# Overlapping the end of the attention pipeline with the start of the FFN, and moving the first expert's slot transposes earlier (raw Bass, five engines)

A Trainium2 kernel in raw Bass, reviewed for correctness before it was run.

## The reference

~~~python
import numpy as np
import jax
import jax.numpy as jnp
def _softmax(x, axis=-1):
    return jax.nn.softmax(x, axis=axis)
def _gelu(x):
    return jax.nn.gelu(x, approximate=True)
def _silu(x):
    return jax.nn.silu(x)
def _sigmoid(x):
    return jax.nn.sigmoid(x)
def _layernorm(x, axis=-1, eps=1e-05):
    m = jnp.mean(x, axis=axis, keepdims=True)
    v = jnp.var(x, axis=axis, keepdims=True)
    return (x - m) / jnp.sqrt(v + eps)
def _scatter_add(tgt, idx, src, axis=0):
    return tgt.at[idx].add(src)
def _segment_sum(src, seg, n):
    return jax.ops.segment_sum(src, seg, n)
kernel_name = 'mk_xattn_ffn_d1_seqx_r8_e5087b'
def setup_inputs(seed: int=0):
    np.random.seed(seed)
    _w = jnp.asarray
    def _rec_inputs():
        import jax
        import jax.numpy as jnp
        _rk = jax.random.key(seed)
        x = 7.22e-05 + 1 * jax.random.normal(jax.random.fold_in(_rk, 1), (64, 64, 128), jnp.float32)
        _lenS = 64 - jax.random.randint(jax.random.fold_in(_rk, 7), (64,), 0, max(1, 64 // 4) + 1, jnp.int32)
        _lenS2 = 64 - jax.random.randint(jax.random.fold_in(_rk, 8), (64,), 0, max(1, 64 // 4) + 1, jnp.int32)
        _ctx_1024P = jax.random.normal(jax.random.fold_in(_rk, 11), (64, 16, 128), jnp.float32)
        _ctx_1024c = jax.random.dirichlet(jax.random.fold_in(_rk, 511), 0.3 * jnp.ones((16,), jnp.float32), (64, 64))
        _ctx_1024t = jnp.einsum('bsk,bkd->bsd', _ctx_1024c, _ctx_1024P)
        _ctx_1024t = _ctx_1024t * jax.lax.rsqrt(jnp.mean(jnp.square(_ctx_1024t)) + 1e-12) * 0.953939
        ctx_1024 = 4.13588e-05 + 0.999923 * (_ctx_1024t + 0.3 * jax.random.normal(jax.random.fold_in(_rk, 611), (64, 64, 128), jnp.float32))
        _validS = jnp.arange(64)[None, :] < _lenS[:, None]
        _validS2 = jnp.arange(64)[None, :] < _lenS2[:, None]
        _causal = jnp.tril(jnp.ones((64, 64), dtype=bool))
        mask_SxS2_bk0 = jnp.logical_not(jnp.broadcast_to(_validS2[0:1, :], (64, 64)))
        return (x, ctx_1024, mask_SxS2_bk0)
    x, ctx_1024, mask_SxS2_bk0 = _rec_inputs()
    def _L0_xattn_setup():
        import jax, jax.numpy as jnp
        import numpy as np
        B, S, DIM, H = (4, 256, 128, 16)
        HD = DIM // H
        SCALE = HD ** (-0.5)
        def _heads(x):
            b, s, _ = x.shape
            return x.reshape(b, s, H, HD).transpose(0, 2, 1, 3)
        key = jax.random.key(seed)
        ks = jax.random.split(key, 7)
        init = 0.02
        return {'query': jax.random.normal(ks[0], (B, S, DIM), dtype=jnp.float32), 'key': jax.random.normal(ks[1], (B, S, DIM), dtype=jnp.float32), 'value': jax.random.normal(ks[2], (B, S, DIM), dtype=jnp.float32), 'attn_mask': jnp.tril(jnp.ones((S, S), dtype=bool)), 'Wq': jax.random.normal(ks[3], (DIM, DIM), dtype=jnp.float32) * init, 'Wk': jax.random.normal(ks[4], (DIM, DIM), dtype=jnp.float32) * init, 'Wv': jax.random.normal(ks[5], (DIM, DIM), dtype=jnp.float32) * init, 'Wo': jax.random.normal(ks[6], (DIM, DIM), dtype=jnp.float32) * init}
    _L0_xattn_all = _L0_xattn_setup()
    _L0_xattn_in = {k: v for k, v in _L0_xattn_all.items() if k in ('Wq', 'Wk', 'Wv', 'Wo')}
    del _L0_xattn_all
    def _L0_ffn_setup():
        import jax, jax.numpy as jnp
        import numpy as np
        import math
        D_MODEL = 128
        D_FF = 512
        NUM_EXPERTS = 8
        NUM_SHARED = 1
        E_ROUTED = NUM_EXPERTS - NUM_SHARED
        TOP_K = 2
        CAP_FACTOR = 1.25
        B, S = (4, 256)
        T = B * S
        CAPACITY = math.ceil(CAP_FACTOR * T * TOP_K / E_ROUTED)
        SHARED_SCALE = 1.0
        def _layernorm(x, g, b, eps=1e-05):
            mu = jnp.mean(x, axis=-1, keepdims=True)
            var = jnp.mean((x - mu) ** 2, axis=-1, keepdims=True)
            return (x - mu) * jax.lax.rsqrt(var + eps) * g + b
        key = jax.random.key(seed)
        ks = jax.random.split(key, 10)
        s = 0.02
        return {'x': jax.random.normal(ks[0], (B, S, D_MODEL), dtype=jnp.float32), 'ln_g': jnp.ones((D_MODEL,), jnp.float32), 'ln_b': jnp.zeros((D_MODEL,), jnp.float32), 'Wr': jax.random.normal(ks[1], (D_MODEL, E_ROUTED), jnp.float32) * s, 'W1': jax.random.normal(ks[2], (E_ROUTED, D_MODEL, D_FF), jnp.float32) * s, 'W3': jax.random.normal(ks[3], (E_ROUTED, D_MODEL, D_FF), jnp.float32) * s, 'W2': jax.random.normal(ks[4], (E_ROUTED, D_FF, D_MODEL), jnp.float32) * s, 'W1s': jax.random.normal(ks[5], (D_MODEL, D_FF), jnp.float32) * s, 'W3s': jax.random.normal(ks[6], (D_MODEL, D_FF), jnp.float32) * s, 'W2s': jax.random.normal(ks[7], (D_FF, D_MODEL), jnp.float32) * s}
    _L0_ffn_all = _L0_ffn_setup()
    _L0_ffn_in = {k: v for k, v in _L0_ffn_all.items() if k in ('ln_g', 'ln_b', 'Wr', 'W1', 'W3', 'W2', 'W1s', 'W3s', 'W2s')}
    del _L0_ffn_all
    return {'x': x, 'ctx_1024': ctx_1024, 'mask_SxS2_bk0': mask_SxS2_bk0, 'L0_xattn_Wq': _L0_xattn_in['Wq'], 'L0_xattn_Wk': _L0_xattn_in['Wk'], 'L0_xattn_Wv': _L0_xattn_in['Wv'], 'L0_xattn_Wo': _L0_xattn_in['Wo'], 'L0_ffn_ln_g': _L0_ffn_in['ln_g'], 'L0_ffn_ln_b': _L0_ffn_in['ln_b'], 'L0_ffn_Wr': _L0_ffn_in['Wr'], 'L0_ffn_W1': _L0_ffn_in['W1'], 'L0_ffn_W3': _L0_ffn_in['W3'], 'L0_ffn_W2': _L0_ffn_in['W2'], 'L0_ffn_W1s': _L0_ffn_in['W1s'], 'L0_ffn_W3s': _L0_ffn_in['W3s'], 'L0_ffn_W2s': _L0_ffn_in['W2s']}
def reference(x, ctx_1024, mask_SxS2_bk0, L0_xattn_Wq, L0_xattn_Wk, L0_xattn_Wv, L0_xattn_Wo, L0_ffn_ln_g, L0_ffn_ln_b, L0_ffn_Wr, L0_ffn_W1, L0_ffn_W3, L0_ffn_W2, L0_ffn_W1s, L0_ffn_W3s, L0_ffn_W2s):
    import jax
    import jax.numpy as jnp
    def _L0_xattn_ref(query, key, value, attn_mask, Wq, Wk, Wv, Wo):
        import jax, jax.numpy as jnp
        import numpy as np
        B, S, DIM, H = (4, 256, 128, 16)
        HD = DIM // H
        SCALE = HD ** (-0.5)
        def _heads(x):
            b, s, _ = x.shape
            return x.reshape(b, s, H, HD).transpose(0, 2, 1, 3)
        q = _heads(query @ Wq.T)
        k = _heads(key @ Wk.T)
        v = _heads(value @ Wv.T)
        logits = jnp.einsum('bhqd,bhkd->bhqk', q, k) * SCALE
        mask = attn_mask[None, None, :, :]
        masked = jnp.where(mask, logits, -1000000000.0)
        weights = jax.nn.softmax(masked, axis=-1)
        weights = weights * mask.astype(weights.dtype)
        denom = jnp.maximum(weights.sum(axis=-1, keepdims=True), 1e-09)
        weights = weights / denom
        out = jnp.einsum('bhqk,bhkd->bhqd', weights, v)
        out = out.transpose(0, 2, 1, 3).reshape(query.shape[0], query.shape[1], -1)
        return out @ Wo.T
    def _L0_ffn_ref(x, ln_g, ln_b, Wr, W1, W3, W2, W1s, W3s, W2s):
        import jax, jax.numpy as jnp
        import numpy as np
        import math
        D_MODEL = 128
        D_FF = 512
        NUM_EXPERTS = 8
        NUM_SHARED = 1
        E_ROUTED = NUM_EXPERTS - NUM_SHARED
        TOP_K = 2
        CAP_FACTOR = 1.25
        B, S = (4, 256)
        T = B * S
        CAPACITY = math.ceil(CAP_FACTOR * T * TOP_K / E_ROUTED)
        SHARED_SCALE = 1.0
        def _layernorm(x, g, b, eps=1e-05):
            mu = jnp.mean(x, axis=-1, keepdims=True)
            var = jnp.mean((x - mu) ** 2, axis=-1, keepdims=True)
            return (x - mu) * jax.lax.rsqrt(var + eps) * g + b
        Bx, Sx, D = x.shape
        Tn = Bx * Sx
        h = _layernorm(x, ln_g, ln_b).reshape(Tn, D)
        logits = h @ Wr
        top_vals, top_idx = jax.lax.top_k(logits, TOP_K)
        gates = jax.nn.softmax(top_vals, axis=-1)
        idx = top_idx.T.reshape(-1)
        gat = gates.T.reshape(-1)
        tok = jnp.tile(jnp.arange(Tn), TOP_K)
        onehot = jax.nn.one_hot(idx, E_ROUTED, dtype=jnp.int32)
        pos = jnp.sum(jnp.cumsum(onehot, axis=0) * onehot, axis=-1) - 1
        keep = pos < CAPACITY
        pos_c = jnp.where(keep, pos, CAPACITY)
        xe = jnp.zeros((E_ROUTED, CAPACITY, D), h.dtype).at[idx, pos_c].set(h[tok], mode='drop')
        a = jnp.einsum('ecd,edf->ecf', xe, W1)
        b = jnp.einsum('ecd,edf->ecf', xe, W3)
        ye = jnp.einsum('ecf,efd->ecd', jax.nn.silu(a) * b, W2)
        out_slots = ye[jnp.clip(idx, 0, E_ROUTED - 1), jnp.clip(pos_c, 0, CAPACITY - 1)]
        out_slots = out_slots * (gat * keep.astype(gat.dtype))[:, None]
        routed = jnp.zeros((Tn, D), h.dtype).at[tok].add(out_slots)
        shared = jax.nn.silu(h @ W1s) * (h @ W3s) @ W2s
        out = routed + SHARED_SCALE * shared
        return out.reshape(Bx, Sx, D)
    x = x + _L0_xattn_ref(_layernorm(x, axis=-1), ctx_1024, ctx_1024, mask_SxS2_bk0, L0_xattn_Wq, L0_xattn_Wk, L0_xattn_Wv, L0_xattn_Wo)
    x = x + _L0_ffn_ref(_layernorm(x, axis=-1), L0_ffn_ln_g, L0_ffn_ln_b, L0_ffn_Wr, L0_ffn_W1, L0_ffn_W3, L0_ffn_W2, L0_ffn_W1s, L0_ffn_W3s, L0_ffn_W2s)
    return x
_drawn_inputs = setup_inputs
def setup_inputs(seed=0):
    import zlib
    import numpy as np
    out = dict(_drawn_inputs(seed))
    spreads = {'L0_ffn_ln_g': (1.0, 0.6), 'L0_ffn_ln_b': (0.0, 0.8)}
    factors = {'L0_xattn_Wq': 8.0,
     'L0_xattn_Wk': 8.0,
     'L0_ffn_Wr': 8.0,
     'L0_ffn_W1': 8.0,
     'L0_ffn_W3': 8.0,
     'L0_ffn_W2': 8.0,
     'L0_ffn_W1s': 4.363,
     'L0_ffn_W3s': 4.321,
     'L0_ffn_W2s': 4.323}
    for name, (base, spread) in spreads.items():
        noise = np.random.default_rng([zlib.crc32(name.encode()), seed]).standard_normal(out[name].shape)
        drawn = base * np.exp(spread * noise) if base else spread * noise
        out[name] = jnp.asarray(drawn.astype(out[name].dtype))
    for name, factor in factors.items():
        out[name] = (out[name] * factor).astype(out[name].dtype)
    return out
~~~

## The kernel before

This version passed the check below.

Parts that the change does not touch are left out, as marked.

~~~python
from contextlib import ExitStack
import concourse.bass as bass
from concourse import mybir
F32 = mybir.dt.float32
F16 = mybir.dt.float16
BF16 = mybir.dt.bfloat16
I32 = mybir.dt.int32
U32 = mybir.dt.uint32
U8 = mybir.dt.uint8
ALU = mybir.AluOpType
ACT = mybir.ActivationFunctionType
X = mybir.AxisListType.X
P = 128
EPS = 1e-5
CAPACITY_TOKENS = 4 * 256
TOP_K = 2
BANKS = 8
BANK = 512
def at_least(engine, semaphore, value):
    if isinstance(value, int) and value <= 0:
        return
    engine.wait_ge(semaphore, value)
# ... lines 23 to 29 left out
def xattn_moe(nc, x, ctx, mask, wq, wk, wv, wo, ln_g, ln_b, wr, w1, w3, w2, w1s, w3s, w2s, normed, out):
    B, S, D = x.shape
    T = B * S
    NT = T // P
    H = 16
    HD = D // H
    SCALE = float(HD) ** -0.5
    E, _, F = w1.shape
    FB = F // P
    CAP = -(-5 * CAPACITY_TOKENS * TOP_K // (4 * E))
    EB = -(-CAP // P)
    NB = E * EB
    G = P // 32
    J = H // G
    HH = H // 2
    CH = 4
    NC = NT // CH
# ... lines 47 to 51 left out
    with ExitStack() as stack:
        def sb(name, shape, dtype=F32):
            return stack.enter_context(nc.sbuf_tensor(name, shape, dtype))
        def sem(name):
            return stack.enter_context(nc.semaphore(name))
        bank = [stack.enter_context(nc.psum_tensor(f"bank{i}", [P, BANK], F32)) for i in range(BANKS)]
# ... lines 58 to 104 left out
        CT = TOP_K * NT
# ... lines 106 to 129 left out
        LC = 8
        VALS = 5
# ... lines 132 to 195 left out
        t_stored = [sem("t_stored0"), sem("t_stored1")]
        t_transposed = sem("t_transposed")
        h_ready = sem("h_ready")
        routed = sem("routed")
        logits_ready = sem("logits_ready")
# ... lines 201 to 206 left out
        table_ready = sem("table_ready")
        gathered = [sem(f"gathered{e}") for e in range(E)]
        up_done = sem("up_done")
        silu_ready = sem("silu_ready")
        gated_ready = sem("gated_ready")
        down_done = sem("down_done")
        summed = sem("summed")
        zero_ready = sem("zero_ready")
        out_stored = sem("out_stored")
        xe_transposed = sem("xe_transposed")
        xe_ready = sem("xe_ready")
        ye_ready = sem("ye_ready")
        scattered = sem("scattered")
        COUNT_SLOT = 10
        TABLE_SLOT = 18
        def down_bank(n, k):
            return bank[k][:, 0:P] if n == NC + E - 1 else bank[4 + n % 2][:, k * P:(k + 1) * P]
        block = stack.enter_context(nc.Block())
        FIRST, LAST = -3, NT + 3
        LOOP_FROM, LOOP_TO = 4, NT - 4
        SPLIT = 24
        def pipeline(engine, step, before=None):
            for i in range(FIRST, LOOP_FROM):
                if before and i in before:
                    before[i]()
                step(i, i % 2)
            if before and LOOP_FROM in before:
                before[LOOP_FROM]()
            with engine.Fori(LOOP_FROM // 2, LOOP_TO // 2, 1) as pair:
                step(pair * 2, 0)
                step(pair * 2 + 1, 1)
            for i in range(LOOP_TO, LAST):
                if before and i in before:
                    before[i]()
                step(i, i % 2)
        def live(n):
            return not isinstance(n, int) or 0 <= n < NT
        @block.sync
        def _(sp):
# ... lines 246 to 253 left out
            for n in range(1, 4):
                sp.dma_start(x_sb[:, n * q:(n + 1) * q, :], x_tiles[:, n * q:(n + 1) * q, :]).then_inc(x_loaded[1], 16)
            sp.dma_start(g_col[:, :], ln_g.rearrange("(p a) -> p a", a=1)).then_inc(small_loaded, 16)
            sp.dma_start(b_col[:, :], ln_b.rearrange("(p a) -> p a", a=1)).then_inc(small_loaded, 16)
            sp.dma_start(wr_sb[:, :], wr).then_inc(small_loaded, 16)
            sp.dma_start(w1_sb[:, E, :], w1s).then_inc(shared_loaded, 16)
            sp.dma_start(w3_sb[:, E, :], w3s).then_inc(shared_loaded, 16)
            sp.dma_start(w2_sb[:, E, :, :], w2s.rearrange("(f p) d -> p f d", p=P)).then_inc(shared_loaded, 16)
            with sp.Fori(1, NT // 2, 1) as pair:
                for par in range(2):
# ... lines 264 to 277 left out
            with sp.Fori(0, NC, 1) as c:
                sp.wait_ge(summed, c + 1)
                sp.dma_start(out_tiles[:, bass.ds(c * CH, CH), :], x_sb[:, bass.ds(c * CH, CH), :]).then_inc(out_stored, 16)
            sp.wait_ge(scattered, 16 * EB * E)
        @block.gpsimd
        def _(pool):
# ... lines 284 to 287 left out
            pool.affine_select(out=ident[:, :], in_=ident[:, :], compare_op=ALU.not_equal, fill=1.0, base=0,
                               pattern=[[-1, P]], channel_multiplier=1).then_inc(pool_consts, 1)
            const(pool.memset(v_block[:], 0.0))
            const(pool.memset(group_mask[:], 0.0))
# ... lines 292 to 296 left out
            def apart(ins):
                done[0] += 1
                ins.then_inc(pool_consts, 1)
                pool.wait_ge(pool_consts, done[0])
            for half in range(2):
                for par in range(2):
# ... lines 303 to 306 left out
            pool.affine_select(out=upto[:, :], in_=upto[:, :], compare_op=ALU.is_ge, fill=0.0, base=0,
                               pattern=[[1, P]], channel_multiplier=-1).then_inc(pool_consts, 1)
            pool.iota(j_index[:], pattern=[[1, J], [0, P]], base=0, channel_multiplier=0).then_inc(pool_consts, 1)
            pool.iota(p_index[:, :], pattern=[[0, 1]], base=0, channel_multiplier=1).then_inc(pool_consts, 1)
            pool.iota(iota_i[:, :], pattern=[[1, P]], base=0, channel_multiplier=0).then_inc(pool_consts, 1)
            pool.iota(tile_index[:, :], pattern=[[1, NT]], base=1, channel_multiplier=0).then_inc(pool_consts, 1)
            pool.memset(ones_b[:, :], 1.0).then_inc(pool_consts, 1)
            pool.memset(zeros[:, :], 0.0).then_inc(pool_consts, 1)
            pool.memset(zero_rows[:, :], 0.0).then_inc(zero_ready, 1)
            def keep_tile(n, par):
# ... lines 317 to 324 left out
            for par in range(2):
                pool.wait_ge(t_stored[par], 16 * (NC // 2))
            for e in range(E):
                for k in range(EB):
                    s = e * EB + k
                    pool.indirect_dma_start(xe[:, s, :], None, normed,
                                            bass.IndirectOffsetOnAxis(ap=from_row[:, s:s + 1].bitcast(U32), axis=0))\
                        .then_inc(gathered[e], 16)
            pool.wait_ge(out_stored, 16 * (NC + 1))
            for e in range(E):
                at_least(pool, scattered, 16 * EB * e)
                for k in range(EB):
                    s = e * EB + k
                    pool.wait_ge(ye_ready, s + 1)
                    pool.indirect_dma_start(out, bass.IndirectOffsetOnAxis(ap=to_row[:, s:s + 1].bitcast(U32), axis=0),
                                            ye[:, e % 2, k, :], None, compute_op=ALU.add).then_inc(scattered, 16)
        POOL_CONSTS = 1 + 8 + G + 1 + 4 + 2
        @block.tensor
        def _(pe):
            pe.wait_ge(pool_consts, 1)
            pe.wait_ge(w_loaded, 64)
            for n in range(4):
# ... lines 347 to 349 left out
            def transpose_inputs(n, par):
                at_least(pe, qk_low, n)
                pe.wait_ge(ctx_loaded[par], (n // 2 + 1) * 16 if isinstance(n, int) else (n - par) * 8 + 16)
                at_least(pe, xn_ready, n + 1)
                pe.transpose(bank[2][:, 0:P], xn[:, par, :], ident[:, :])
                pe.transpose(bank[2][:, P:2 * P], ctx_sb[:, par, :], ident[:, :]).then_inc(xc_transposed, 1)
            def project_qk(n, par):
                at_least(pe, xc_ready, n + 1)
# ... lines 358 to 392 left out
            def weigh_values(n, par, half):
# ... lines 394 to 397 left out
                W = 2 * (HD + 1)
# ... lines 399 to 406 left out
            def transpose_att(n):
                at_least(pe, att_ready, n + 1)
                at_least(pe, x1_ready, n)
                pe.transpose(bank[7][:, 0:P], att[:, :, :].rearrange("p h d -> p (h d)"), ident[:, :])\
                  .then_inc(att_transposed, 1)
            def project_out(n):
                at_least(pe, att_copied, n + 1)
                pe.matmul(bank[7][:, P:2 * P], att_t[:, :], w_t[:, 3, :], start=True, stop=True)\
                  .then_inc(att_projected, 1)
            def step(i, par):
                if live(i + 1):
                    project_qk(i + 1, 1 - par)
# ... lines 419 to 426 left out
                if live(i - 1):
                    transpose_probs(i - 1, 1 - par, 1)
                if live(i):
                    score(i, par, 1)
                if live(i - 1):
                    weigh_values(i - 1, 1 - par, 0)
                if live(i - 2):
                    project_out(i - 2)
                if live(i - 1):
                    weigh_values(i - 1, 1 - par, 1)
                if live(i + 1):
                    project_v(i + 1, 1 - par)
            pipeline(pe, step)
            def to_hidden(c):
                pe.wait_ge(t_ready, c + 1)
                at_least(pe, h_ready, c - 1)
                for k in range(CH):
                    ins = pe.transpose(bank[5 + c % 2][:, k * P:(k + 1) * P], t_sb[:, c % 2, k, :], ident[:, :])
                ins.then_inc(t_transposed, 1)
            def route(c):
                pe.wait_ge(h_ready, c + 1)
                at_least(pe, logits_ready, c)
                for k in range(CH):
                    t = c * CH + k
                    ins = pe.matmul(bank[7][:, k * E:(k + 1) * E], h_t[:, t * P:(t + 1) * P], wr_sb[:, :],
                                    start=True, stop=True)
                ins.then_inc(routed, 1)
            def count_choices():
                pe.wait_ge(onehot_ready, 1)
                flat = one_hot_b[:, :, :].rearrange("p c e -> p (c e)")
                pe.matmul(bank[6][:, 0:CT * E], upto[:, :], flat, start=True, stop=True)
                pe.matmul(bank[7][:, 0:CT * E], ones_b[:, :], flat, start=True, stop=True).then_inc(counted, 1)
            def fill_table(part):
                pe.wait_ge(carried_ready, part + 1)
                for ct in range(part * LC, (part + 1) * LC):
                    half = ct // LC % 2
                    ins = pe.matmul(bank[6][:, 0:VALS * NB], at_lane[:, half, ct % LC, :],
                                    carried[:, half, ct % LC, :, :].rearrange("p v n -> p (v n)"),
                                    start=(ct == 0), stop=(ct == CT - 1))
                ins.then_inc(tabled, 1)
            def up(n, f, e, rhs):
# ... lines 468 to 470 left out
                pe.matmul(bank[a + 1][:, 0:width], w3_sb[:, e, f * P:(f + 1) * P], rhs, start=True, stop=True)\
                  .then_inc(up_done, 1)
            def down(n, k, e, tiles):
                if k >= tiles:
                    return
                if k == 0:
                    pe.wait_ge(gated_ready, n * FB + FB)
                    at_least(pe, summed, min(n - 1, NC))
                    at_least(pe, ye_ready, (n - 1 - NC) * EB)
                for f in range(FB):
                    ins = pe.matmul(down_bank(n, k), gated[:, n % 2, f, k * P:(k + 1) * P],
                                    w2_sb[:, e, f, :], start=(f == 0), stop=(f == FB - 1))
                ins.then_inc(down_done, 1)
            def shared_slot(n, f):
                up(n, f, E, h_t[:, n * CH * P:(n + 1) * CH * P])
                if n:
                    down(n - 1, f, E, CH)
            to_hidden(0)
            to_hidden(1)
            pe.wait_ge(shared_loaded, 48)
            pe.wait_ge(h_ready, 1)
            for f in range(FB):
                shared_slot(0, f)
                for c in range(2 * f, 2 * f + 2):
                    route(c)
                    if c + 2 < NC:
                        to_hidden(c + 2)
            for n in range(1, NC):
                for f in range(FB):
                    slot = n * FB + f
                    shared_slot(n, f)
                    if slot == COUNT_SLOT:
                        count_choices()
                    if TABLE_SLOT <= slot < TABLE_SLOT + CT // LC:
                        fill_table(slot - TABLE_SLOT)
            def transpose_slots(e):
                pe.wait_ge(gathered[e], 16 * EB)
                at_least(pe, xe_ready, e)
                for k in range(EB):
                    ins = pe.transpose(bank[7][:, k * P:(k + 1) * P], xe[:, e * EB + k, :], ident[:, :])
                ins.then_inc(xe_transposed, 1)
            pe.wait_ge(experts_loaded, 48)
            transpose_slots(0)
            for e in range(E):
                pe.wait_ge(xe_ready, e + 1)
                for f in range(FB):
                    up(NC + e, f, e, xe_t[:, e % 2, :, :].rearrange("p k n -> p (k n)"))
                    down(NC + e - 1, f, e - 1 if e else E, EB if e else CH)
                if e + 1 < E:
                    transpose_slots(e + 1)
            for k in range(EB):
                down(NC + E - 1, k, E - 1, EB)
        @block.scalar
        def _(act):
            act.wait_ge(w_transposed, 1)
            act.activation(w_t[:, :, :], bank[0][:, :].rearrange("p (n m) -> p n m", n=4), ACT.Copy).then_inc(w_ready, 1)
            def normalise(n, par):
                if isinstance(n, int) and n == 0:
                    act.wait_ge(x_scaled, 1)
                at_least(act, xc_transposed, n - 1)
                act.activation(xn[:, par, :], x_sb[:, bass.ds(n, 1), :].rearrange("p a d -> p (a d)"), ACT.Identity,
                               scale=rstd[:, bass.ds(n, 1)], bias=shift[:, bass.ds(n, 1)]).then_inc(xn_ready, 1)
# ... lines 533 to 556 left out
            def exponentials(n, par, half):
                at_least(act, shift_ready, n * 2 + (half + 1))
                act.activation(probs[:, par, half, :], shifted[:, half, :, :].rearrange("p h k -> p (h k)"), ACT.Exp,
                               scale=SCALE).then_inc(exp_ready, 1)
            def place_values(n, par):
                at_least(act, v_projected, n + 1)
                for half in range(2):
                    rows = slice(half * S, (half + 1) * S)
                    ins = act.activation(
                        v_block[rows, par, :, :, half, 0:HD].rearrange("p b h d -> p (b h) d"),
                        bank[3][rows, 0:2 * P].rearrange("p (h a d) -> p h a d", a=2, d=HD)[:, :, half, :], ACT.Copy)
                    ins.then_inc(v_placed, 1)
            def step(i, par):
                if live(i + 1):
                    high_parts(i + 1)
# ... lines 572 to 577 left out
                if live(i - 1):
                    copy_probs(i - 1, 0)
                if live(i - 2):
                    copy_att(i - 2)
                if live(i):
                    place_values(i, par)
                if live(i - 1):
                    copy_probs(i - 1, 1)
                if live(i + 3):
                    normalise(i + 3, 1 - par)
                if live(i):
                    exponentials(i, par, 0)
            act.wait_ge(pool_consts, POOL_CONSTS)
            pipeline(act, step, {LOOP_FROM: lambda: act.wait_ge(x_scaled, 2)})
            def normalise_chunk(c):
                if c * CH in (0, SPLIT):
                    act.wait_ge(t_scaled, 1 + (c * CH) // SPLIT)
                at_least(act, t_transposed, c - 1)
                at_least(act, t_stored[c % 2], c // 2 * 16)
                for t in range(c * CH, (c + 1) * CH):
                    ins = act.activation(t_sb[:, c % 2, t % CH, :], x_sb[:, t, :], ACT.Identity,
                                         scale=rstd[:, t:t + 1], bias=shift[:, t:t + 1])
                ins.then_inc(t_ready, 1)
            def silu_slot(n, f, width):
                act.wait_ge(up_done, n * FB + (f + 1))
                at_least(act, gated_ready, n * FB + (f - 1))
                act.activation(silu[:, f % 2, 0:width], bank[2 * (f % 2)][:, 0:width], ACT.Silu)\
                   .then_inc(silu_ready, 1)
            normalise_chunk(0)
            normalise_chunk(1)
            normalise_chunk(2)
            for f in range(FB):
                silu_slot(0, f, CH * P)
                for c in range(2 * f + 3, min(2 * f + 5, NC)):
                    normalise_chunk(c)
            with act.Fori(1, 3, 1) as n:
                for f in range(FB):
                    silu_slot(n, f, CH * P)
            act.wait_ge(gate_exp_in, 1)
            act.activation(gate_e[:, :], gate_d[:, :], ACT.Exp).then_inc(gate_exp, 1)
            with act.Fori(3, NC, 1) as n:
                for f in range(FB):
                    silu_slot(n, f, CH * P)
            for e in range(E):
                for f in range(FB):
                    silu_slot(NC + e, f, EB * P)
        @block.vector
        def _(dve):
            chain = Chain(dve, dve_step)
            then = chain.then
            def newton_steps(out_, v, scratch, steps):
                for _ in range(steps):
                    then(dve.tensor_tensor(scratch, out_, out_, ALU.mult))
                    then(dve.scalar_tensor_tensor(out=scratch, in0=scratch, scalar=-0.5, in1=v, op0=ALU.mult, op1=ALU.mult))
                    then(dve.scalar_tensor_tensor(out=out_, in0=scratch, scalar=1.5, in1=out_, op0=ALU.add, op1=ALU.mult))
            def start_scales(tiles, factor, constant):
                even, odd = stats_all[:, tiles, 1], stats_all[:, tiles, 4]
                scratch, root = newton[:, tiles], rstd[:, tiles].bitcast(I32)
                dve.tensor_tensor(sq_sum[:, tiles], stats_all[:, tiles, 2], stats_all[:, tiles, 5], ALU.add)
                dve.tensor_tensor(mean2[:, tiles], even, odd, ALU.add)
                then(dve.tensor_tensor(scratch, even, odd, ALU.subtract))
                then(dve.tensor_tensor(scratch, scratch, scratch, ALU.mult))
                then(dve.scalar_tensor_tensor(out=sq_sum[:, tiles], in0=scratch, scalar=D / 4.0, in1=sq_sum[:, tiles],
                                              op0=ALU.mult, op1=ALU.add))
                then(dve.tensor_scalar(variance[:, tiles], sq_sum[:, tiles], factor / D, constant, ALU.mult, ALU.add))
                then(dve.tensor_scalar(root, variance[:, tiles].bitcast(I32), 1, None, ALU.logical_shift_right))
                then(dve.tensor_scalar(root, root, -1.0, float(0x5f3759df), ALU.mult, ALU.add))
            def finish_scales(tiles):
                newton_steps(rstd[:, tiles], variance[:, tiles], newton[:, tiles], 3)
                return dve.scalar_tensor_tensor(out=shift[:, tiles], in0=mean2[:, tiles], scalar=-0.5,
                                                in1=rstd[:, tiles], op0=ALU.mult, op1=ALU.mult)
            def input_stats(first, last):
                for n in range(first, last):
                    ins = dve.bn_stats(stats_all[:, n, :], x_sb[:, n, :])
                then(ins)
            Q = NT // 4
            dve.wait_ge(x_loaded[0], 16)
            input_stats(0, Q)
            start_scales(slice(0, Q), 1.0, EPS)
            finish_scales(slice(0, Q)).then_inc(x_scaled, 1)
            dve.wait_ge(pool_step, 6)
            dve.wait_ge(mask_loaded, 16 * 2)
            then(dve.tensor_scalar(mask_bias[0:S, :], mask_u8[0:S, :], -1.0, 1e9 / SCALE, ALU.add, ALU.mult))
            then(dve.tensor_reduce(row_any[:, :], mask_u8[:, :], X, ALU.max))
            dve.wait_ge(pool_consts, POOL_CONSTS)
            then(dve.tensor_copy(q_select[:, :], ident[:, 0:S]))
            then(dve.tensor_scalar(p_head[:, :], p_index[:, :], 3, J - 1, ALU.logical_shift_right, ALU.bitwise_and))
# ... lines 665 to 673 left out
            def subtract_max(n, half):
                at_least(dve, max_ready, n * 2 + (half + 1))
                at_least(dve, exp_ready, n * 2 + (half - 1))
                dve.tensor_tensor(shifted[:, half, :, :], bank[half][:, :].rearrange("p (h k) -> p h k", k=S),
                                  row_max[:, half, :].unsqueeze(2).to_broadcast([P, HH, S]), ALU.subtract)\
                   .then_inc(shift_ready, 1)
            def low_parts(n):
                at_least(dve, qk_high, n + 1)
# ... lines 682 to 702 left out
            def divide_by_sums(n):
                dve.wait_ge(att_step, n * 2 + 2)
                dve.scalar_tensor_tensor(out=att[:, :, :], in0=sums[:, :, 0:HD], scalar=row_any[:, 0:1],
                                         in1=att_inv[:, :].unsqueeze(2).to_broadcast([P, H, HD]),
                                         op0=ALU.mult, op1=ALU.mult).then_inc(att_ready, 1)
            def add_residual(n, par):
                at_least(dve, att_projected, n + 1)
                at_least(dve, x1_kept, n - 1)
                dve.tensor_tensor(x1_now[:, par, :], x_sb[:, bass.ds(n, 1), :].rearrange("p a d -> p (a d)"),
                                  bank[7][:, P:2 * P], ALU.add).then_inc(x1_ready, 1)
            def take_stats(n, par):
                at_least(dve, x1_ready, n + 1)
                dve.bn_stats(stats_now[:, par, :], x1_now[:, par, :]).then_inc(stats_ready, 1)
            def step(i, par):
                if live(i - 3):
                    add_residual(i - 3, 1 - par)
# ... lines 719 to 726 left out
                if live(i - 2):
                    divide_by_sums(i - 2)
                if live(i + 1):
                    spread_k(i + 1, 1 - par)
                if live(i):
                    find_max(i, 0)
                if live(i - 3):
                    take_stats(i - 3, 1 - par)
                if live(i):
                    subtract_max(i, 0)
                    find_max(i, 1)
                    subtract_max(i, 1)
            def scale_tokens(first, last):
                dve.wait_ge(x1_kept, last)
                start_scales(slice(first, last), 1.0 + EPS, EPS * EPS)
                finish_scales(slice(first, last)).then_inc(t_scaled, 1)
            def other_stats(n):
                if n == 1:
                    dve.wait_ge(x_loaded[1], 16 * 3)
                input_stats(n * Q, (n + 1) * Q)
            others = slice(Q, NT)
            pipeline(dve, step, {-1: lambda: other_stats(1), 0: lambda: other_stats(2), 1: lambda: other_stats(3),
                                 2: lambda: start_scales(others, 1.0, EPS),
                                 3: lambda: finish_scales(others).then_inc(x_scaled, 1),
                                 NT + 1: lambda: scale_tokens(0, SPLIT)})
            scale_tokens(SPLIT, NT)
            def scale_chunk(c):
                dve.wait_ge(t_transposed, c + 1)
                dve.tensor_scalar(h_t[:, c * CH * P:(c + 1) * CH * P], bank[5 + c % 2][:, :], g_col[:, 0:1],
                                  b_col[:, 0:1], ALU.mult, ALU.add).then_inc(h_ready, 1)
            def keep_logits(c):
                dve.wait_ge(routed, c + 1)
                dve.tensor_copy(logits[:, c * CH:(c + 1) * CH, :],
                                bank[7][:, 0:CH * E].rearrange("p (k e) -> p k e", k=CH)).then_inc(logits_ready, 1)
            spread = [P, NT, E]
            def largest(c):
                source = logits
                if c:
                    then(dve.scalar_tensor_tensor(out=rest[:, :, :], in0=one_hot[:, 0:NT, :], scalar=-3e38,
                                                  in1=logits[:, :, :], op0=ALU.mult, op1=ALU.add))
                    source = rest
                then(dve.tensor_reduce(top[:, c, :], source[:, :, :], X, ALU.max))
                then(dve.tensor_tensor(eq[:, :, :], source[:, :, :], top[:, c, :].unsqueeze(2).to_broadcast(spread),
                                       ALU.is_equal))
            def choose(c):
                then(dve.tensor_tensor(eq[:, :, :], eq[:, :, :], by_index[:, :].unsqueeze(1).to_broadcast(spread), ALU.mult))
                then(dve.tensor_reduce(pick[:, :], eq[:, :, :], X, ALU.max))
                then(dve.tensor_tensor(one_hot[:, c * NT:(c + 1) * NT, :], eq[:, :, :],
                                       pick[:, :].unsqueeze(2).to_broadcast(spread), ALU.is_equal))
            def pass_choices():
                dve.tensor_copy(one_hot_b[:, :, :], one_hot[:, :, :]).then_inc(onehot_ready, 1)
                dve.tensor_tensor(gate_d[:, :], top[:, 1, :], top[:, 0, :], ALU.subtract).then_inc(gate_exp_in, 1)
            def index_tables():
                then(dve.tensor_copy(e_index[:, :], iota_i[:, 0:E]))
                then(dve.tensor_scalar(by_index[:, :], e_index[:, :], -1.0, float(E), ALU.mult, ALU.add))
                for c in range(TOP_K):
                    then(dve.tensor_copy(vals[:, c * NT:(c + 1) * NT, 0], tile_index[:, :]))
                then(dve.tensor_copy(p_index_f[:, :], p_index[:, :]))
                then(dve.tensor_copy(vals[:, :, 1], p_index_f[:, 0:1].to_broadcast([P, CT])))
                then(dve.tensor_copy(lane[:, :], iota_i[:, :]))
                then(dve.tensor_copy(blocks[:, :], iota_i[:, 0:NB]))
# ... lines 788 to 829 left out
            def carry_values(part):
# ... lines 831 to 835 left out
                then(dve.tensor_tensor(at_block[:, :, :], blocks[:, :].unsqueeze(1).to_broadcast([P, LC, NB]),
                                       blk_b[:, w].unsqueeze(2).to_broadcast([P, LC, NB]), ALU.is_equal))
                dve.tensor_tensor(carried[:, half, :, :, :],
                                  at_block[:, :, :].unsqueeze(2).to_broadcast([P, LC, VALS, NB]),
                                  vals[:, w, :].unsqueeze(3).to_broadcast([P, LC, VALS, NB]), ALU.mult)\
                   .then_inc(carried_ready, 1)
            def read_table():
                dve.wait_ge(tabled, CT // LC)
                then(dve.tensor_copy(table[:, :, :], bank[6][:, 0:VALS * NB].rearrange("p (v n) -> p v n", v=VALS)))
                then(dve.tensor_scalar(used[:, :], table[:, 0, :], 0.5, None, ALU.is_gt))
                then(dve.scalar_tensor_tensor(out=token[:, :], in0=table[:, 0, :], scalar=float(P), in1=table[:, 1, :],
                                              op0=ALU.mult, op1=ALU.add))
                then(dve.tensor_scalar(token[:, :], token[:, :], -float(P), 0.0, ALU.add, ALU.max))
                then(dve.tensor_copy(from_row[:, :], token[:, :]))
                then(dve.tensor_scalar(spare[:, :], p_index_f[:, 0:1].to_broadcast([P, NB]), float(T), None, ALU.add))
                then(dve.tensor_tensor(token[:, :], token[:, :], spare[:, :], ALU.subtract))
                then(dve.tensor_tensor(token[:, :], token[:, :], used[:, :], ALU.mult))
                then(dve.tensor_tensor(to_row[:, :], token[:, :], spare[:, :], ALU.add))
                then(dve.tensor_tensor(slot_gate[:, :], table[:, 2, :], table[:, 3, :], ALU.add))
                dve.tensor_tensor(slot_gate[:, :], slot_gate[:, :], table[:, 4, :], ALU.add).then_inc(table_ready, 1)
            def gate_slot(n, f, width):
                dve.wait_ge(silu_ready, n * FB + (f + 1))
                at_least(dve, down_done, down_count(n - 1))
                dve.tensor_tensor(gated[:, n % 2, f, 0:width], silu[:, f % 2, 0:width],
                                  bank[2 * (f % 2) + 1][:, 0:width], ALU.mult).then_inc(gated_ready, 1)
            def down_count(units):
                return min(units, NC) * CH + max(units - NC, 0) * EB
            def add_shared(n):
                dve.wait_ge(down_done, down_count(n + 1))
                rows = x_sb[:, n * CH:(n + 1) * CH, :]
                dve.tensor_tensor(rows, rows, bank[4 + n % 2][:, :].rearrange("p (k d) -> p k d", k=CH), ALU.add)\
                   .then_inc(summed, 1)
            dve.wait_ge(small_loaded, 16 * 3)
            scale_chunk(0)
            scale_chunk(1)
            index_tables()
            for f in range(FB):
                for c in range(2 * f + 2, min(2 * f + 4, NC)):
                    keep_logits(c - 2)
                    scale_chunk(c)
                gate_slot(0, f, CH * P)
            keep_logits(NC - 2)
            keep_logits(NC - 1)
            gate_slot(1, 0, CH * P)
            dve.wait_ge(logits_ready, NC)
            largest(0)
            gate_slot(1, 1, CH * P)
            choose(0)
            gate_slot(1, 2, CH * P)
            largest(1)
            gate_slot(1, 3, CH * P)
            choose(1)
            gate_slot(2, 0, CH * P)
            add_shared(0)
# ... lines 890 to 903 left out
            gate_slot(3, 3, CH * P)
            weigh_choices()
            split_gates()
            for slot in range(4 * FB, 6 * FB):
                gate_slot(slot // FB, slot % FB, CH * P)
                if slot % FB == 0:
                    add_shared(slot // FB - 2)
                carry_values(slot - 4 * FB)
            for slot in range(6 * FB, NC * FB):
                gate_slot(slot // FB, slot % FB, CH * P)
                if slot % FB == 0:
                    add_shared(slot // FB - 2)
                if slot == 6 * FB + 2:
                    read_table()
            def scale_slots(e):
                dve.wait_ge(xe_transposed, e + 1)
                at_least(dve, up_done, (NC + e - 1) * FB)
                dve.tensor_scalar(xe_t[:, e % 2, :, :], bank[7][:, 0:EB * P].rearrange("p (k n) -> p k n", k=EB),
                                  g_col[:, 0:1], b_col[:, 0:1], ALU.mult, ALU.add).then_inc(xe_ready, 1)
            def gate_output(e, k):
                n = NC + e
                dve.wait_ge(down_done, down_count(n) + k + 1)
                at_least(dve, scattered, 16 * EB * (e - 1))
                s = e * EB + k
                dve.tensor_scalar(ye[:, e % 2, k, :], down_bank(n, k), slot_gate[:, s:s + 1], None,
                                  ALU.mult).then_inc(ye_ready, 1)
            def gate_outputs(e):
                for k in range(EB):
                    gate_output(e, k)
            dve.wait_ge(table_ready, 1)
            scale_slots(0)
            for e in range(E):
                n = NC + e
                for f in range(FB):
                    gate_slot(n, f, EB * P)
                    if f == 0 and e < 2:
                        add_shared(NC - 2 + e)
                    if f == 0 and e >= 2:
                        gate_outputs(e - 2)
                if e + 1 < E:
                    scale_slots(e + 1)
            gate_outputs(E - 2)
            gate_outputs(E - 1)
def kernel(x, ctx_1024, mask_SxS2_bk0, L0_xattn_Wq, L0_xattn_Wk, L0_xattn_Wv, L0_xattn_Wo, L0_ffn_ln_g, L0_ffn_ln_b,
           L0_ffn_Wr, L0_ffn_W1, L0_ffn_W3, L0_ffn_W2, L0_ffn_W1s, L0_ffn_W3s, L0_ffn_W2s):
    import numpy as np
    import concourse.bacc as bacc
    from concourse.bass_utils import run_bass_kernel_spmd
    given = [x, ctx_1024, mask_SxS2_bk0, L0_xattn_Wq, L0_xattn_Wk, L0_xattn_Wv, L0_xattn_Wo, L0_ffn_ln_g, L0_ffn_ln_b,
             L0_ffn_Wr, L0_ffn_W1, L0_ffn_W3, L0_ffn_W2, L0_ffn_W1s, L0_ffn_W3s, L0_ffn_W2s]
    names = ["x", "ctx", "mask", "wq", "wk", "wv", "wo", "ln_g", "ln_b", "wr", "w1", "w3", "w2", "w1s", "w3s", "w2s"]
    nc = bacc.Bacc("TRN2", target_bir_lowering=False, num_devices=1)
    arrays, args = {}, []
    for name, a in zip(names, given):
        a = np.ascontiguousarray(a)
        arrays[f"in_{name}"] = a
        args.append(nc.dram_tensor(f"in_{name}", a.shape, mybir.dt.from_np(a.dtype), kind="ExternalInput").ap())
    B, S, D = x.shape
    normed = nc.dram_tensor("normed", (B * S, D), F32, kind="Internal").ap()
    out = nc.dram_tensor("out_rows", (B * S + P, D), F32, kind="ExternalOutput").ap()
    xattn_moe(nc, *args, normed, out)
    got = run_bass_kernel_spmd(nc, [arrays], core_ids=[0]).results[0]["out_rows"]
    return got[0:B * S].reshape(B, S, D)
~~~

## The change

The change removes idle time at two seams of the kernel. The first two FFN chunks are normalised, transposed and scaled inside the last attention steps, through PSUM banks 0 and 3, which attention has finished with by then, and the first shared matmuls are issued there too. The second batch of token scales and the index tables move behind the first shared slots. The first expert's gathered rows are transposed during the last shared unit, and each later expert's after the second slot of the expert before it.

~~~diff
--- before.py
+++ after.py
@@ -218,10 +218,13 @@
         ye_ready = sem("ye_ready")
         scattered = sem("scattered")
         COUNT_SLOT = 10
         TABLE_SLOT = 18
+        FIRST_GATHER_SLOT = 30
         def down_bank(n, k):
             return bank[k][:, 0:P] if n == NC + E - 1 else bank[4 + n % 2][:, k * P:(k + 1) * P]
+        def hidden_bank(c):
+            return bank[(0, 3)[c] if c < 2 else 5 + c % 2]
         block = stack.enter_context(nc.Block())
         FIRST, LAST = -3, NT + 3
         LOOP_FROM, LOOP_TO = 4, NT - 4
         SPLIT = 24
@@ -435,14 +438,20 @@
                 if live(i - 1):
                     weigh_values(i - 1, 1 - par, 1)
                 if live(i + 1):
                     project_v(i + 1, 1 - par)
-            pipeline(pe, step)
             def to_hidden(c):
                 pe.wait_ge(t_ready, c + 1)
-                at_least(pe, h_ready, c - 1)
+                if c == 0:
+                    pe.wait_ge(shift_ready, NT * 2 - 1)
+                elif c == 1:
+                    pe.wait_ge(v_placed, NT * 2)
+                elif c == 3:
+                    pe.wait_ge(att_ready, NT)
+                else:
+                    pe.wait_ge(h_ready, c - 1)
                 for k in range(CH):
-                    ins = pe.transpose(bank[5 + c % 2][:, k * P:(k + 1) * P], t_sb[:, c % 2, k, :], ident[:, :])
+                    ins = pe.transpose(hidden_bank(c)[:, k * P:(k + 1) * P], t_sb[:, c % 2, k, :], ident[:, :])
                 ins.then_inc(t_transposed, 1)
             def route(c):
                 pe.wait_ge(h_ready, c + 1)
                 at_least(pe, logits_ready, c)
@@ -480,18 +489,26 @@
                 for f in range(FB):
                     ins = pe.matmul(down_bank(n, k), gated[:, n % 2, f, k * P:(k + 1) * P],
                                     w2_sb[:, e, f, :], start=(f == 0), stop=(f == FB - 1))
                 ins.then_inc(down_done, 1)
+            def transpose_slots(e):
+                pe.wait_ge(gathered[e], 16 * EB)
+                at_least(pe, xe_ready, e)
+                for k in range(EB):
+                    ins = pe.transpose(bank[7][:, k * P:(k + 1) * P], xe[:, e * EB + k, :], ident[:, :])
+                ins.then_inc(xe_transposed, 1)
             def shared_slot(n, f):
                 up(n, f, E, h_t[:, n * CH * P:(n + 1) * CH * P])
                 if n:
                     down(n - 1, f, E, CH)
-            to_hidden(0)
-            to_hidden(1)
-            pe.wait_ge(shared_loaded, 48)
-            pe.wait_ge(h_ready, 1)
+            def first_slot():
+                pe.wait_ge(shared_loaded, 48)
+                pe.wait_ge(h_ready, 1)
+                shared_slot(0, 0)
+            pipeline(pe, step, {NT: lambda: to_hidden(0), NT + 1: lambda: to_hidden(1), NT + 2: first_slot})
             for f in range(FB):
-                shared_slot(0, f)
+                if f:
+                    shared_slot(0, f)
                 for c in range(2 * f, 2 * f + 2):
                     route(c)
                     if c + 2 < NC:
                         to_hidden(c + 2)
@@ -502,23 +519,18 @@
                     if slot == COUNT_SLOT:
                         count_choices()
                     if TABLE_SLOT <= slot < TABLE_SLOT + CT // LC:
                         fill_table(slot - TABLE_SLOT)
-            def transpose_slots(e):
-                pe.wait_ge(gathered[e], 16 * EB)
-                at_least(pe, xe_ready, e)
-                for k in range(EB):
-                    ins = pe.transpose(bank[7][:, k * P:(k + 1) * P], xe[:, e * EB + k, :], ident[:, :])
-                ins.then_inc(xe_transposed, 1)
+                    if slot == FIRST_GATHER_SLOT:
+                        transpose_slots(0)
             pe.wait_ge(experts_loaded, 48)
-            transpose_slots(0)
             for e in range(E):
                 pe.wait_ge(xe_ready, e + 1)
                 for f in range(FB):
                     up(NC + e, f, e, xe_t[:, e % 2, :, :].rearrange("p k n -> p (k n)"))
                     down(NC + e - 1, f, e - 1 if e else E, EB if e else CH)
-                if e + 1 < E:
-                    transpose_slots(e + 1)
+                    if f == 1 and e + 1 < E:
+                        transpose_slots(e + 1)
             for k in range(EB):
                 down(NC + E - 1, k, E - 1, EB)
         @block.scalar
         def _(act):
@@ -586,10 +598,8 @@
                 if live(i + 3):
                     normalise(i + 3, 1 - par)
                 if live(i):
                     exponentials(i, par, 0)
-            act.wait_ge(pool_consts, POOL_CONSTS)
-            pipeline(act, step, {LOOP_FROM: lambda: act.wait_ge(x_scaled, 2)})
             def normalise_chunk(c):
                 if c * CH in (0, SPLIT):
                     act.wait_ge(t_scaled, 1 + (c * CH) // SPLIT)
                 at_least(act, t_transposed, c - 1)
@@ -597,15 +607,16 @@
                 for t in range(c * CH, (c + 1) * CH):
                     ins = act.activation(t_sb[:, c % 2, t % CH, :], x_sb[:, t, :], ACT.Identity,
                                          scale=rstd[:, t:t + 1], bias=shift[:, t:t + 1])
                 ins.then_inc(t_ready, 1)
+            act.wait_ge(pool_consts, POOL_CONSTS)
+            pipeline(act, step, {LOOP_FROM: lambda: act.wait_ge(x_scaled, 2),
+                                 NT - 1: lambda: normalise_chunk(0), NT: lambda: normalise_chunk(1)})
             def silu_slot(n, f, width):
                 act.wait_ge(up_done, n * FB + (f + 1))
                 at_least(act, gated_ready, n * FB + (f - 1))
                 act.activation(silu[:, f % 2, 0:width], bank[2 * (f % 2)][:, 0:width], ACT.Silu)\
                    .then_inc(silu_ready, 1)
-            normalise_chunk(0)
-            normalise_chunk(1)
             normalise_chunk(2)
             for f in range(FB):
                 silu_slot(0, f, CH * P)
                 for c in range(2 * f + 3, min(2 * f + 5, NC)):
@@ -614,9 +625,11 @@
                 for f in range(FB):
                     silu_slot(n, f, CH * P)
             act.wait_ge(gate_exp_in, 1)
             act.activation(gate_e[:, :], gate_d[:, :], ACT.Exp).then_inc(gate_exp, 1)
-            with act.Fori(3, NC, 1) as n:
+            for f in range(FB):
+                silu_slot(3, f, CH * P)
+            with act.Fori(4, NC, 1) as n:
                 for f in range(FB):
                     silu_slot(n, f, CH * P)
             for e in range(E):
                 for f in range(FB):
@@ -735,26 +748,31 @@
                 if live(i):
                     subtract_max(i, 0)
                     find_max(i, 1)
                     subtract_max(i, 1)
-            def scale_tokens(first, last):
+            def start_token_scales(first, last):
                 dve.wait_ge(x1_kept, last)
                 start_scales(slice(first, last), 1.0 + EPS, EPS * EPS)
+            def finish_token_scales(first, last):
                 finish_scales(slice(first, last)).then_inc(t_scaled, 1)
+            def scale_chunk(c):
+                dve.wait_ge(t_transposed, c + 1)
+                dve.tensor_scalar(h_t[:, c * CH * P:(c + 1) * CH * P], hidden_bank(c)[:, :], g_col[:, 0:1],
+                                  b_col[:, 0:1], ALU.mult, ALU.add).then_inc(h_ready, 1)
             def other_stats(n):
                 if n == 1:
                     dve.wait_ge(x_loaded[1], 16 * 3)
                 input_stats(n * Q, (n + 1) * Q)
             others = slice(Q, NT)
+            def first_chunk():
+                dve.wait_ge(small_loaded, 16 * 3)
+                scale_chunk(0)
             pipeline(dve, step, {-1: lambda: other_stats(1), 0: lambda: other_stats(2), 1: lambda: other_stats(3),
                                  2: lambda: start_scales(others, 1.0, EPS),
                                  3: lambda: finish_scales(others).then_inc(x_scaled, 1),
-                                 NT + 1: lambda: scale_tokens(0, SPLIT)})
-            scale_tokens(SPLIT, NT)
-            def scale_chunk(c):
-                dve.wait_ge(t_transposed, c + 1)
-                dve.tensor_scalar(h_t[:, c * CH * P:(c + 1) * CH * P], bank[5 + c % 2][:, :], g_col[:, 0:1],
-                                  b_col[:, 0:1], ALU.mult, ALU.add).then_inc(h_ready, 1)
+                                 NT - 3: lambda: start_token_scales(0, SPLIT),
+                                 NT - 2: lambda: finish_token_scales(0, SPLIT),
+                                 NT + 1: first_chunk, NT + 2: lambda: scale_chunk(1)})
             def keep_logits(c):
                 dve.wait_ge(routed, c + 1)
                 dve.tensor_copy(logits[:, c * CH:(c + 1) * CH, :],
                                 bank[7][:, 0:CH * E].rearrange("p (k e) -> p k e", k=CH)).then_inc(logits_ready, 1)
@@ -864,17 +882,23 @@
                 dve.wait_ge(down_done, down_count(n + 1))
                 rows = x_sb[:, n * CH:(n + 1) * CH, :]
                 dve.tensor_tensor(rows, rows, bank[4 + n % 2][:, :].rearrange("p (k d) -> p k d", k=CH), ALU.add)\
                    .then_inc(summed, 1)
-            dve.wait_ge(small_loaded, 16 * 3)
-            scale_chunk(0)
-            scale_chunk(1)
-            index_tables()
+            def scale_slots(e):
+                dve.wait_ge(xe_transposed, e + 1)
+                at_least(dve, up_done, (NC + e - 1) * FB)
+                dve.tensor_scalar(xe_t[:, e % 2, :, :], bank[7][:, 0:EB * P].rearrange("p (k n) -> p k n", k=EB),
+                                  g_col[:, 0:1], b_col[:, 0:1], ALU.mult, ALU.add).then_inc(xe_ready, 1)
             for f in range(FB):
                 for c in range(2 * f + 2, min(2 * f + 4, NC)):
                     keep_logits(c - 2)
                     scale_chunk(c)
                 gate_slot(0, f, CH * P)
+                if f == 0:
+                    start_token_scales(SPLIT, NT)
+                    finish_token_scales(SPLIT, NT)
+                if f == 1:
+                    index_tables()
             keep_logits(NC - 2)
             keep_logits(NC - 1)
             gate_slot(1, 0, CH * P)
             dve.wait_ge(logits_ready, NC)
@@ -912,15 +936,12 @@
             for slot in range(6 * FB, NC * FB):
                 gate_slot(slot // FB, slot % FB, CH * P)
                 if slot % FB == 0:
                     add_shared(slot // FB - 2)
-                if slot == 6 * FB + 2:
+                if slot == TABLE_SLOT + CT // LC:
                     read_table()
-            def scale_slots(e):
-                dve.wait_ge(xe_transposed, e + 1)
-                at_least(dve, up_done, (NC + e - 1) * FB)
-                dve.tensor_scalar(xe_t[:, e % 2, :, :], bank[7][:, 0:EB * P].rearrange("p (k n) -> p k n", k=EB),
-                                  g_col[:, 0:1], b_col[:, 0:1], ALU.mult, ALU.add).then_inc(xe_ready, 1)
+                if slot == FIRST_GATHER_SLOT:
+                    scale_slots(0)
             def gate_output(e, k):
                 n = NC + e
                 dve.wait_ge(down_done, down_count(n) + k + 1)
                 at_least(dve, scattered, 16 * EB * (e - 1))
@@ -930,19 +951,18 @@
             def gate_outputs(e):
                 for k in range(EB):
                     gate_output(e, k)
             dve.wait_ge(table_ready, 1)
-            scale_slots(0)
             for e in range(E):
                 n = NC + e
                 for f in range(FB):
                     gate_slot(n, f, EB * P)
                     if f == 0 and e < 2:
                         add_shared(NC - 2 + e)
                     if f == 0 and e >= 2:
                         gate_outputs(e - 2)
-                if e + 1 < E:
-                    scale_slots(e + 1)
+                    if f == 1 and e + 1 < E:
+                        scale_slots(e + 1)
             gate_outputs(E - 2)
             gate_outputs(E - 1)
 def kernel(x, ctx_1024, mask_SxS2_bk0, L0_xattn_Wq, L0_xattn_Wk, L0_xattn_Wv, L0_xattn_Wo, L0_ffn_ln_g, L0_ffn_ln_b,
            L0_ffn_Wr, L0_ffn_W1, L0_ffn_W3, L0_ffn_W2, L0_ffn_W1s, L0_ffn_W3s, L0_ffn_W2s):
~~~

## The check

The check is the build for the chip, then a run in the instruction-level simulator with its race detector on. The run must end, and the outputs must be finite and agree with the reference within bounds. The ways it can end:

A. it passes
B. a data race: two accesses to the same memory (SBUF, PSUM or DRAM) that nothing orders, a PSUM bank conflict among them
C. a semaphore race: a wait that different increments can meet, or an increment or clear that is not ordered with a wait and can change what the wait sees
D. deadlock or hang: instructions wait on each other for ever, whether the build finds the cycle, the simulator stops, or the run times out
E. NaN or inf turns up in an output or on the way
F. wrong values: finite, but they differ from the reference by more than the check allows
G. a read of memory that was never written or still holds another tile's data, or an access out of bounds
H. the build refuses the kernel: no space, an operand or instruction that the hardware rules do not allow, or a check of the builder such as low-precision accumulation
I. the chip stops the program with an error

## The review, before the run

Sizes: NT=32, NC=8, CH=4, FB=4, E=7, EB=3, CT=64, LC=8. The pipeline's static tail is i=28..34, so every new hook key (29 to 34) falls inside it.

**Token scales.** `start_token_scales(0, SPLIT)` runs before DVE step 29 and waits for `x1_kept` 24. DVE has by then issued `add_residual` and `take_stats` up to tile 25, so the wait can be met. It also implies that attention's reads of `rstd` and `shift` for tiles 0..23 are over. Tiles 24..31 are rescaled only after `x1_kept` 32. Safe.

**Hidden chunks.**
- Chunk 0 writes bank 0 after `shift_ready` 63, which is `subtract_max(31, 0)`, the last read of that bank.
- Chunk 1 writes bank 3 after `v_placed` 64. `place_values` increments twice per tile, so this covers tile 31.
- Chunks 2 and 3 use banks 5 and 6. PE has already passed `weigh_values(31)` and the `att_ready` 32 wait of `transpose_att(31)`. The uses of these banks are partly in omitted code.
- From chunk 4 on, `h_ready` c-1 covers the previous reader of the same bank.
- `t_sb` is still guarded by `t_transposed` and `t_stored`.

**First shared slots.** `up(0,0)` overwrites banks 0 and 1 after `h_ready` 1. That increment follows `subtract_max(31,1)` and `scale_chunk(0)` on DVE. `up(0,1)` uses banks 2 and 3 and follows `route(1)`, which waits for `h_ready` 2. Safe.

**Bank 7 deserves the least trust.** `project_out(31)` writes `bank[7][:, P:2*P]` in PE step 33. DVE reads it in `add_residual(31)`, in DVE step 34.

After step 33, PE runs `first_slot`, a step 34 with no visible live work, and then `route(0)`. `route(0)` writes `bank[7][:, k * E:(k + 1) * E]`. Its only waits are `pe.wait_ge(h_ready, c + 1)`, here 1, and `at_least(pe, logits_ready, c)`, which is skipped at zero.

Before the change, `h_ready` 1 came after the whole DVE pipeline, so it implied that `add_residual(31)` had finished. Now `scale_chunk(0)` runs before DVE step 33 and `scale_chunk(1)` before step 34, so neither `h_ready` 1 nor 2 covers that read. `transpose_att(31)` waits only for `x1_ready` 31, which is tile 30. No visible PE wait asks for `x1_ready` 32.

A PE write and a DVE read of one bank on all four quadrants are therefore unordered. The columns are disjoint (0..27 against 128..255), so values should survive in the simulator. The Trainium skill's page "PSUM — Partial Sum Buffer" says disjoint columns of the same bank and quadrant still collide. The kernel itself follows that rule: `transpose_att` waits for `x1_ready` n before writing the other half of bank 7.

The two fp32 matmuls of `up(0,0)` probably delay `route(0)` past the read. That is timing, not an ordering. A detector that looked only at overlap in time or at bytes might miss it.

**Deadlock.** ACT's chunk 0 needs DVE before step 30. PE's chunk 0 needs ACT before step 31. DVE's first chunk needs PE before step 32. Each edge points backwards in the pipeline. `t_scaled` 2 follows `gate_slot(0,0)`, which needs only chunks up to 3; ACT's chunk 6 waits for it later. No cycle.

**Expert phase.**
- `read_table` stays at slot 26 (18+8), after `fill_table` parts at slots 18..25.
- At slot 30 `gathered[0]` implies `table_ready`, hence that bank 7's count reads are done.
- `transpose_slots(e+1)` waits for `xe_ready` e+1, so bank 7 has been drained.
- `scale_slots(e+1)` waits for `up_done` (NC+e)*FB before reusing `xe_t[(e+1)%2]`.
- PE and DVE place these calls at matching slots.

**The rest.** ACT's peeled unit 3 keeps the same counts. `index_tables` still precedes its first use in `choose(0)`. The arithmetic and shapes are the same as before, and no new uninitialised read appears.

Chances: A 34%, B 56%, C 2%, D 3%, E 1%, F 2%, G 1%, H 1%, I 0%.

Forecast: B.

## The result

The version failed with a data race.

~~~text
PsumBankConflict: PSUM bank conflict (core 0): DVE READ(bank7) and the earlier PE WRITE(bank7) both use PSUM bank 7, partitions 0-31, and nothing orders them: the earlier instruction is PE instruction #2002 and engine DVE is only synchronized with PE instructions through #1996. Two engines may not access one 2048-byte PSUM bank within the same 32-partition quadrant at the same time, reads included and whether or not their bytes overlap (here partitions 0-127 on PE and 0-127 on DVE): the bank is one single-ported RAM per partition and the hardware does not arbitrate. On trn2 the NEFF runs to completion and NRT reports TRAINIUM_NC_ERROR_TYPE_PSUM_COLLISION (NRT_EXEC_COMPLETED_WITH_ERR, code 1004), a colliding read can return corrupted data and a colliding Activation or DVE write is mostly dropped; measured for every pairing of a PE write, an Activation read or write and a DVE read or write in one block, clean across quadrants and across banks. Order the two with a semaphore wait, or put them on different banks. (neuron-cc's scheduler fences such pairs, in a pass concourse does not run; Tile serializes the accesses to each PSUM bank.)
Prior Instruction I-1291 :  PE Matmult out=[dt.float32@bank7_set+21:[[512, 128], [1, 7]]] in=[dt.float32@wr_sb_set:[[7, 128], [1, 7]], dt.float32@h_t_set+384:[[4096, 128], [1, 128]]] start_tensor_calc=True stop_tensor_calc=True tile_size=(128, 128) tile_position=(0, 0)  update:S[routed]++1
Current Instruction I-3000 : DVE TensorTensor wait:S[x1_kept]>=30 out=[dt.float32@x1_now_set+128:[[256, 128], [1, 128]]] in=[dt.float32@x_sb_set+3968:[[4096, 128], [1, 128]], dt.float32@bank7_set+128:[[512, 128], [1, 128]]] op=AluOpType.add  update:S[x1_ready]++1
~~~

## The repair

A later version passed the same check. Against the failing version:

~~~diff
--- before.py
+++ after.py
@@ -448,18 +448,20 @@
                 elif c == 3:
                     pe.wait_ge(att_ready, NT)
                 else:
                     pe.wait_ge(h_ready, c - 1)
                 for k in range(CH):
                     ins = pe.transpose(hidden_bank(c)[:, k * P:(k + 1) * P], t_sb[:, c % 2, k, :], ident[:, :])
                 ins.then_inc(t_transposed, 1)
             def route(c):
                 pe.wait_ge(h_ready, c + 1)
+                if c == 0:
+                    pe.wait_ge(x1_ready, NT)
                 at_least(pe, logits_ready, c)
                 for k in range(CH):
                     t = c * CH + k
                     ins = pe.matmul(bank[7][:, k * E:(k + 1) * E], h_t[:, t * P:(t + 1) * P], wr_sb[:, :],
                                     start=True, stop=True)
                 ins.then_inc(routed, 1)
             def count_choices():
                 pe.wait_ge(onehot_ready, 1)
                 flat = one_hot_b[:, :, :].rearrange("p c e -> p (c e)")
~~~

## Why

The two instructions in the message identify themselves by their offsets.

- **The PE write** goes to `bank7_set+21` in 7 columns and reads `h_t_set+384`. With E=7 and P=128 that is k=3 and t=3, so it is the last matmul of `route(0)`. It carries `S[routed]++1`.
- **The DVE read** takes `x_sb_set+3968`, which is 31*128, and `bank7_set+128`. It waits for `x1_kept` 30, which is n-1. So it is `add_residual(31)`, the last attention tile's residual sum.

**Order on PE.** `project_out(31)` runs in step 33 and writes `bank[7][:, P:2*P]`. Then come the hook `NT + 2: first_slot`, step 34, and `route(0)`. Before its matmuls `route(0)` has only `pe.wait_ge(h_ready, c + 1)`, which is 1, and `at_least(pe, logits_ready, c)`, which is dropped because the value is 0.

**Order on DVE.** The hooks are `NT + 1: first_chunk, NT + 2: lambda: scale_chunk(1)`. `scale_chunk(0)` therefore runs before step 33 and raises `h_ready` to 1. `add_residual(31)` runs in step 34, because `step` calls `add_residual(i - 3, ...)`. PE may pass its `h_ready` wait after `project_out(31)` and before bank 7 has been read.

Before the change, `scale_chunk(0)` stood after the entire DVE pipeline, so the same `h_ready` wait also meant that `add_residual(31)` was done. That second meaning was written nowhere, and the move removed it.

In the other direction, DVE's read waits on `att_projected` 32, which covers `project_out(31)` but no later PE instruction. The message says DVE is synchronized with PE only through #1996, and the write is #2002. Counting back four matmuls of `route(0)` and two of `up(0, 0)` from #2002 lands on `project_out(31)`. This assumes that waits are not numbered and that `up` issues two matmuls, and part of `up` is left out.

The columns 21..27 and 128..255 do not overlap. The message objects to the shared bank and quadrant, bytes aside, so this is a bank conflict and not an overlap of bytes.

**The repair.** All of it is these two lines:

`if c == 0:`
`    pe.wait_ge(x1_ready, NT)`

In the printed code only `add_residual` increments `x1_ready`, once per live tile. The value 32 is reached when `add_residual(31)` completes. The wait stands before the first matmul of `route(0)`, so the read comes before the write. This cures the fault, because a real semaphore edge now separates the two accesses.

Only chunk 0 needs it. `route(1)` already waits for `logits_ready` 1, which `keep_logits(0)` raises after the DVE pipeline has ended.

The wait adds no visible cycle. `add_residual(31)` needs `att_projected` 32 from PE's earlier `project_out(31)`, and `scale_chunk(1)` ahead of it needs `to_hidden(1)`, which also stands before `route(0)` on PE. The repaired version ran to its end.

The rest of the change stayed in the passing version as it was: chunks 0 and 1 through banks 0 and 3, the split token scales, the peeled unit 3 and the earlier expert transposes. None of it trips the check. Keeping both `scale_chunk(0)` and `scale_chunk(1)` after the DVE pipeline should also restore the order, at the cost of the overlap (not run).

The evidence does not settle how the two accesses would fall in time on hardware, or whether any output value was wrong, since the check stopped at the conflict.

## On a chip

Yes, if the two accesses overlap in time: the Trainium skill's page "PSUM — Partial Sum Buffer" records a PE write against a VectorE read in one bank and quadrant as a collision even at disjoint columns. The run would then end with status 1004, and `add_residual(31)` could read wrong values into `x1_now` for the last tile. Whether they overlap on a given run depends on timing, and no chip run is shown.

## The review in hindsight

The review was right about the place, the pair and the letter. The deciding step was asking what `h_ready` 1 used to imply: "Before the change, `h_ready` 1 came after the whole DVE pipeline, so it implied that `add_residual(31)` had finished." It then placed `scale_chunk(0)` before step 33 and `add_residual(31)` in step 34, and found that no visible PE wait asks for `x1_ready` 32. That is the wait the repair adds.

One remark was weak: "The two fp32 matmuls of `up(0,0)` probably delay `route(0)` past the read." No times were worked out for it, and the message names the PE write as the earlier access. The guess left out that DVE could still have the rest of step 33 and a 512-column `scale_chunk(1)` to run before the read. It probably helped keep the chance of a pass at 34%. The review did say that timing is not an ordering, so the forecast did not rest on it.

It also did not note that `route(1)` is already covered by `logits_ready` 1, which shows why a wait for chunk 0 alone is enough.

## What to carry to other kernels

When an increment is moved earlier on its engine, list every wait on that semaphore and ask which earlier instructions of that engine the wait used to cover without saying so. Each such access to a shared buffer or bank that nothing else orders has to be ordered again, for example by a wait as here, or put on a different buffer or bank. In PSUM make this check by bank and 32-partition quadrant, because disjoint columns do not separate two engines. Look closely at first trips, where a guard such as `at_least(..., 0)` vanishes.
